# Mode-power tokens through one attention layer and one merged feed-forward layer

A Trainium2 kernel in raw Bass, and a series of changes to it. Each change is traced through the code, then its result is given.

A first block builds the power tables and the weights, and splits each weight into a high and a low part. A second block then runs `step(i, u)` on five engines for i from -1 to 17, over 17 token groups, the CLS group first. In step i the engines load group i + 1, attend over group i and run the feed-forward of group i - 1; `hw`, `hh`, `hl` and `htok` come in pairs chosen by the parity `u`. Each product takes 24 matmuls, `hh` times both weight parts and then `hl` times the high part, into `Q` or `F`, while `T` holds scores and then tokens and `HT` holds transposes. Semaphores that rise by a fixed amount per step order the engines, and most waits name the count for their own i.

## The inputs

The reference program's inputs, by name, type and shape:

~~~text
x: float32 [32, 64, 64, 2]
cls_tok: float32 [1, 1, 1024]
L0_tok_A_abslog: float32 [64, 64]
L0_tok_A_phase: float32 [64, 64]
L0_attn_Wq: float32 [1024, 32, 32]
L0_attn_bq: float32 [32, 32]
L0_attn_Wk: float32 [1024, 32, 8]
L0_attn_bk: float32 [32, 8]
L0_attn_Wv: float32 [1024, 32, 8]
L0_attn_bv: float32 [32, 8]
L0_ffn_W: float32 [1024, 1024]
L0_ffn_bias: float32 [1024]
L0_ffn_A: float32 [16, 16, 1024]
L0_ffn_Bf: float32 [16, 1024, 16]
L0_ffn_coeffs: float32 [16]
L0_ffn_scales: float32 [16]
~~~

## The kernel

This version passes the check below. Parts that the changes do not touch are left out, as marked.

~~~python
from contextlib import ExitStack
import concourse.bass as bass
import numpy as np
from concourse import mybir
ALU = mybir.AluOpType
ACT = mybir.ActivationFunctionType
AX_X = mybir.AxisListType.X
F32 = mybir.dt.float32
F32R = mybir.dt.float32r
P = 128
C, H, N, L = 32, 64, 64, 1024
K = L // P
R, S, B = 4, 4, 8
D, G, J = 32, 8, 4
QK = 2 * G * D
QKV = 3 * G * D
ER = 256
GROUPS = 1 + H // R
GV = G + 1
EPS = 1e-5
T_B1, T_B2, T_AR, T_AI, T_ALL = 0, 16, 32, 40, 48
Z_B, Z_A, Z_V, Z_ALL = 0, 16, 24, 32
HALVES = 2
RING = 4
RING = 4
LORA_BANKS = 3
F_LO_POOL = 3
W_PARTS = ["keys and values, 0", "keys and values, 1", "queries"]
WEIGHT_ORDER = [0, 1, 2, 3, 4, *W_PARTS[:2], 5, W_PARTS[2], 6, 7]
F1_FIRST, F1_SECOND = 5, 2 * K + 2
C_ID, C_PERM, C_MV, C_MQ, C_MK, C_POW = 0, 128, 256, 260, 264, 268
C_OFF = C_POW + Z_ALL
C_ALL = C_OFF + 1
ROUND = 1.5 * 2.0 ** 23
INV_HI = float(np.floor(2.0 ** 14 / (2 * np.pi)) / 2.0 ** 14)
INV_LO = float(1 / (2 * np.pi) - INV_HI)
TWO_PI = 6.283185
def constants():
    c = np.zeros((P, C_ALL), np.float32)
    p = np.arange(P)
    c[p, C_ID + p] = 1
    r, s, b = p // 32, p % 32 // 8, p % 8
    c[32 * s + 4 * b + r, C_PERM + p] = 1
    c[p, C_MV + p // 32] = 1
    c[p, C_MQ + p % 16 // 4] = 1
    c[p, C_MK + p % 4] = 1
    c[:, C_POW + Z_B:C_POW + Z_A] = 8 * np.arange(16)
    c[:, C_POW + Z_A:C_POW + Z_V] = 128 * np.arange(8)
    c[:, C_POW + Z_V:C_POW + Z_ALL] = np.arange(8)
    c[:N, C_OFF] = 0.25
    return c
def part_maps():
    m = np.zeros((P, 5, P), np.float32)
    n = np.arange(N)
    for i, ((top, top_sign), (low, low_sign)) in enumerate([
            ((1, -1), (0, 1)), ((0, 1), (0, 1)), ((1, 1), (1, 1)), ((0, 1), (1, -1)), ((1, -1), (0, -1))]):
        m[N * top + n, i, n] = top_sign
        m[N * low + n, i, N + n] = low_sign
    return m
class Chain:
    def __init__(self, eng, sem):
        self.eng, self.sem, self.n, self.past = eng, sem, 0, 0
    def __call__(self, ins):
        self.n += 1
        ins.then_inc(self.sem, 1)
        self.eng.wait_ge(self.sem, self.past + self.n)
    def enter(self, i, per_pass):
        self.past, self.at, self.per_pass = i * per_pass, self.n, per_pass
    def leave(self, passes):
        assert self.n - self.at == self.per_pass, (self.n - self.at, self.per_pass)
        self.n, self.past = self.at + passes * self.per_pass, 0
def tower(nc, x, modes, cls, wq, wkv, bq, bkv, wt, fbias, fa, fb, gates, const, maps, out):
    ctx = ExitStack()
    with ctx:
        sem = lambda name: ctx.enter_context(nc.semaphore(name))
        def sb(name, shape, dt=F32, into=ctx):
            return into.enter_context(nc.sbuf_tensor(name, shape, dt))
        with ExitStack() as under_wh:
            ring = sb("ring", [P, RING, L], F32, under_wh)
            part = sb("part", [P, 5, P], F32, under_wh)
            bq_raw = sb("bq_raw", [P, L], F32, under_wh)
        wh = sb("wh", [P, K, QKV], F32R)
        with ExitStack() as under_wl:
            wsum = sb("wsum", [P, K, QKV], F32, under_wl)
        wl = sb("wl", [P, K, QKV], F32R)
        fh = sb("fh", [P, K, L], F32R)
        with ExitStack() as under_fl:
# ... lines 88 to 92 left out
        qkv_bias, ffn_bias = sb("qkv_bias", [P, QKV]), sb("ffn_bias", [P, L])
        clst = sb("clst", [P, K])
        stat = sb("stat", [P, 16])
        half = sb("half", [P, 1])
# ... lines 97 to 101 left out
        T = ctx.enter_context(nc.psum_tensor("T", [P, L], F32))
        Q = ctx.enter_context(nc.psum_tensor("Q", [P, L], F32))
        HT = ctx.enter_context(nc.psum_tensor("HT", [P, L], F32))
        F = ctx.enter_context(nc.psum_tensor("F", [P, L], F32))
        O = F[:, 0:B * R * GV].rearrange("p (b r g) -> p b r g", b=B, r=R)
        OTOK = F[:, 512:768]
        OT = F[:, 768:1024].rearrange("p (q n) -> p q n", q=2)
        scratch = [nc.dram_tensor(f"qk_scratch{i}", (2, G, P, D), F32, kind="Internal").ap()
                   for i in range(2)]
        with ExitStack() as early:
# ... lines 112 to 140 left out
            GD = G * D
            halves = [slice(H // HALVES * i, H // HALVES * (i + 1)) for i in range(HALVES)]
            w_parts = [(slice(0, K // 2), slice(GD, QKV)), (slice(K // 2, K), slice(GD, QKV)), (slice(0, K), slice(0, GD))]
            with nc.Block() as block:
                @block.sync
                def _(sp):
# ... lines 147 to 157 left out
                    for k in range(K):
                        if k >= RING:
                            sp.wait_ge(wq_summed, k - RING + 1)
                        sp.dma_start(ring[:, k % RING, :], wq.rearrange("(a k) n -> a k n", k=K)[:, k, :]).then_inc(wq_in[k % RING], 16)
                    sp.dma_start(clst[:, :], cls.rearrange("(a k) -> a k", k=K)).then_inc(small_in, 16)
                    sp.dma_start(bq_raw[:, :], bq.partition_broadcast(P)).then_inc(small_in, 16)
                    sp.dma_start(qkv_bias[:, GD:], bkv.partition_broadcast(P)).then_inc(small_in, 16)
                    sp.dma_start(ffn_bias[:, :], fbias.partition_broadcast(P)).then_inc(small_in, 16)
                @block.gpsimd
                def _(pool):
# ... lines 168 to 183 left out
                    pool.wait_ge(ksum_hi_ready, 1)
                    g.tensor_tensor(ksum_lo[:, :], ksum[:, 0, :], ksum_hi[:, :].bitcast(F32), ALU.subtract).then_inc(ksum_split, 1)
                    pool.wait_ge(wkv_in, 16)
                    pool.wait_ge(args_ready, HALVES)
# ... lines 188 to 209 left out
                @block.scalar
                def _(act):
                    for i, hs in enumerate(halves):
                        act.wait_ge(args_ready, i + 1)
                        nc.scalar.activation(arg[:, hs, :], arg[:, hs, :], ACT.Sin, scale=TWO_PI).then_inc(sines_done, 1)
                    for i, hs in enumerate(halves):
                        act.wait_ge(mags_ready, i + 1)
                        nc.scalar.activation(mag[:, hs, :], mag[:, hs, :], ACT.Exp).then_inc(mags_done, 1)
                    act.wait_ge(ksum_ready, 1)
                    nc.scalar.activation(ksum_hi[:, :], ksum[:, 0, :], ACT.Copy).then_inc(ksum_hi_ready, 1)
                    act.wait_ge(mags_done, HALVES)
                    act.wait_ge(base_ready, 1)
                    act.wait_ge(mapped, 1)
                    nc.scalar.activation(vv, F[:, :].rearrange("p (i h b) -> p i h b", i=2, h=H), ACT.Copy).then_inc(v_copied, 1)
                    act.wait_ge(mapped, 2)
                    nc.scalar.activation(z[:, :, :], F[:, :].rearrange("p (i n) -> p i n", i=2)[:, :, 0:H], ACT.Copy).then_inc(z_copied, 1)
                    act.wait_ge(mapped, 3)
                    nc.scalar.activation(tab[:, :, T_B2:T_AR], F[:, :].rearrange("p (h b) -> p h b", h=H), ACT.Copy).then_inc(swapped_copied, 1)
                    act.wait_ge(mapped, 4)
                    nc.scalar.activation(tab[:, :, T_AR:].rearrange("p h (i a) -> p i h a", i=2),
                                         F[:, :].rearrange("p (i h a) -> p i h a", i=2, h=H), ACT.Copy).then_inc(parts_copied, 1)
                    for n in WEIGHT_ORDER:
                        if isinstance(n, str):
                            i = W_PARTS.index(n)
                            ks, at = w_parts[i]
                            act.wait_ge(centred, i + 1)
                            act.wait_ge(wq_summed, K + 1)
                            nc.scalar.activation(wh[:, ks, at], wsum[:, ks, at], ACT.Copy).then_inc(w_hi_done, 1)
                        else:
                            act.wait_ge(merged, n + 1)
                            nc.scalar.activation(fh[:, n, :], stage[:, n, :], ACT.Copy).then_inc(f_hi_done, 1)
                @block.tensor
                def _(pe):
                    mm = nc.tensor.matmul
                    def experts(k):
                        for o in range(2):
                            for q in range(2):
                                m = mm(banks[k % LORA_BANKS][:, 512 * o:512 * o + 512], lora_a[:, q, P * k:P * k + P],
                                       lora_b[:, q, 512 * o:512 * o + 512], start=(q == 0), stop=False)
                    def less_mean(k):
                        for o in range(2):
                            for n, t in enumerate((ksum_hi, ksum_lo)):
                                m = mm(banks[k % LORA_BANKS][:, 512 * o:512 * o + 512], minus[:, :], t[:, 512 * o:512 * o + 512],
                                       start=False, stop=(n == 1))
                        m.then_inc(lora_done, 1)
                    def to_parts(which, powers):
                        for o in range(2):
                            src = powers(o)
                            m = mm(F[:, 512 * o:512 * o + int(np.prod(src.shape[1:]))], part[:, which[o], :], src, start=True, stop=True)
                        m.then_inc(mapped, 1)
# ... lines 260 to 292 left out
                def _(dve):
# ... lines 294 to 317 left out
                    for q in range(2):
                        v.tensor_scalar(lora_a[:, q, :], lora_a[:, q, :], gate[:, 4 + q:5 + q], gate[:, q:q + 1],
                                        ALU.subtract, ALU.mult).then_inc(lora_scaled, 1)
                    off = cst[:, C_OFF:C_OFF + 1]
                    power = cst[:, C_POW:C_POW + Z_ALL].unsqueeze(1).to_broadcast([P, H // HALVES, Z_ALL])
                    for i, hs in enumerate(halves):
# ... lines 324 to 329 left out
                        link(v.tensor_scalar(a, t, ROUND, ROUND, ALU.add, ALU.subtract))
                        v.tensor_tensor(a, t, a, ALU.subtract).then_inc(args_ready, 1)
                    dve.wait_ge(wt_in[1], 16)
                    tt(ksum[:, 1, :], stage[:, K // 2, :], stage[:, K // 2 + 1, :], ALU.add)
# ... lines 334 to 343 left out
                    def sum_wq(k):
                        dve.wait_ge(wq_in[k % RING], 16 * (k // RING + 1))
                        v.tensor_reduce(wsum[:, k, 0:GD], ring[:, k % RING, :].rearrange("p (n j) -> p n j", j=J),
                                        AX_X, ALU.add).then_inc(wq_summed, 1)
                    def merge(k):
                        dve.wait_ge(lora_done, k + 1)
                        v.tensor_tensor(stage[:, k, :], stage[:, k, :], banks[k % LORA_BANKS][:, :], ALU.add).then_inc(merged, 1)
                    def f_lo(k):
                        dve.wait_ge(f_hi_done, k + 1)
                        link(v.tensor_tensor(fl[:, k, :], stage[:, k, :], fh[:, k, :].bitcast(F32), ALU.subtract))
                    def centre(i):
                        ks, at = w_parts[i]
                        dve.wait_ge(kv_mean if i < 2 else q_mean, 1)
                        mean = F[:, at.start - GD:at.stop - GD] if i < 2 else F[:, 2 * GD:3 * GD]
                        w = wsum[:, ks, at]
                        v.tensor_tensor(w, w, mean.unsqueeze(1).to_broadcast(list(w.shape)), ALU.subtract).then_inc(centred, 1)
                    for k in range(RING):
                        sum_wq(k)
# ... lines 362 to 416 left out
        E = sb("E", [P, L])
        ET = sb("ET", [P, B * S, D])
        QA, KB = sb("QA", [P, B, R, D]), sb("KB", [P, B, S, D])
        qkc = sb("qkc", [P, 2, B, D])
        qk, vt = sb("qk", [P, QK]), sb("vt", [P, G, 32])
        VB = sb("VB", [P, B * S, R, GV])
# ... lines 423 to 428 left out
        names = """x_in term_ready powers_ready q_ready tok_done hi_done whole_done lo_done trans_done htok_ready
                 var1_ready rs1_ready qk_done qk_evac v_done vt_ready vb_ready qk_written qk_in
                 kb_ready qb_ready s_done sub_done exp_done et_ready o_done ot_ready ott_done
                 c_ready hi2_done lo2_done otok_read var2_ready h2b_ready f0_done f1_done y0_done y_ready
                 y_out filled dve_passed sp_passed dve_chain act_chain pool_chain""".split()
        s = {n: sem(n) for n in names}
        LAST = GROUPS - 1
        FIRST, PASSES = 3, (LAST - 4) // 2
        def parts(i):
            if not isinstance(i, int):
                return True, True, True, True
            return i >= 1, 0 <= i <= LAST, i < LAST, i + 1 < LAST
        def at_least(i, n):
            return not isinstance(i, int) or i >= n
        def steps(eng, step, chain=None, per_pass=0):
            for i in range(-1, FIRST):
                step(i, i % 2)
            with eng.Fori(0, PASSES) as n:
                if chain:
                    chain.enter(n, per_pass)
                for m in range(2):
                    step(2 * n + (FIRST + m), (FIRST + m) % 2)
            if chain:
                chain.leave(PASSES)
            for i in range(FIRST + 2 * PASSES, LAST + 2):
                step(i, i % 2)
        with nc.Block() as block:
            @block.sync
            def _(sp):
                def wait(name, count):
                    sp.wait_ge(s[name], count)
                    sp.sem_inc(s["sp_passed"])
                def step(i, u):
                    ffn, attend, load, ahead = parts(i)
                    if ahead:
                        if at_least(i, 0):
                            wait("powers_ready", i + 1)
                            wait("term_ready", i + 1)
                        for half_ in range(2):
                            sp.dma_start(xc[N * half_:N * half_ + N, :, :], x[:, :, bass.ds((i + 1) * (R * C), R * C)]).then_inc(s["x_in"], 16)
                    if ffn:
                        wait("y_ready", i)
                        for r in range(R):
                            if isinstance(i, int) and i == 1:
                                n = C // R
                                sp.dma_start(out[n * r:n * r + n, 0, :], E[n * r:n * r + n, :]).then_inc(s["y_out"], 16)
                            else:
                                sp.dma_start(out[:, bass.ds((i - 2) * R + (1 + r), 1), :].rearrange("c o n -> c (o n)"),
                                             E[C * r:C * r + C, :]).then_inc(s["y_out"], 16)
                    if load:
                        wait("qk_evac", i + 2)
                        if at_least(i, 1):
                            wait("qk_in", 16 * i)
                        sp.dma_start(scratch[1 - u].rearrange("i g t d -> t (i g) d"),
                                     qk[:, :].rearrange("p (i d) -> p i d", d=D)).then_inc(s["qk_written"], 16)
                        wait("qk_written", 16 * (i + 2))
                        if at_least(i, 0):
                            wait("qb_ready", i + 1)
                            wait("kb_ready", i + 1)
                        sp.dma_start(qkc[:, :, :, :].rearrange("p i b d -> p i (b d)"),
                                     scratch[1 - u].rearrange("i g (rs b) d -> (g rs) i (b d)", b=B)).then_inc(s["qk_in"], 16)
                steps(sp, step)
                sp.wait_ge(s["y_out"], 64 * GROUPS)
            @block.gpsimd
            def _(pool):
                g = nc.gpsimd
                link = Chain(pool, s["pool_chain"])
                g.tensor_copy(VB[:, :, :, G], mask_v.unsqueeze(1).to_broadcast([P, B * S, R])).then_inc(s["filled"], 1)
                def step(i, u):
                    ffn, attend, load, ahead = parts(i)
                    if ahead:
                        p4 = bass.ds((i + 1) * R, R)
                        pool.wait_ge(s["x_in"], 32 * (i + 2))
                        if at_least(i, 0):
                            pool.wait_ge(s["powers_ready"], i + 1)
                        g.tensor_tensor(pt[:, :, :, :], xi.unsqueeze(2).to_broadcast([P, R, K, C]),
                                        u2[:, p4, :].unsqueeze(3).to_broadcast([P, R, K, C]), ALU.mult).then_inc(s["term_ready"], 1)
                    if load:
                        pool.wait_ge(s["var1_ready"], i + 2)
                        g.tensor_tensor(rs1, var1, half[:, :], ALU.pow).then_inc(s["rs1_ready"], 1)
                    if ahead:
                        if at_least(i, 0):
                            pool.wait_ge(s["tok_done"], i + 1)
                        pool.wait_ge(s["powers_ready"], i + 2)
                        big = lambda at: tab[:, p4, at:at + 8].unsqueeze(3).to_broadcast([P, R, 8, 16])
                        low = lambda at: tab[:, p4, at:at + 16].unsqueeze(2).to_broadcast([P, R, 8, 16])
                        link(g.tensor_tensor(qm[:, :, :, :], big(T_AR), low(T_B1), ALU.mult))
                        link(g.tensor_tensor(qt, big(T_AI), low(T_B2), ALU.mult))
                        g.tensor_tensor(qm[:, :, :, :], qm[:, :, :, :], qt, ALU.add).then_inc(s["q_ready"], 1)
                        pool.wait_ge(s["q_ready"], i + 2)
                    if load:
                        pool.wait_ge(s["qk_in"], 16 * (i + 2))
                        if at_least(i, 0):
                            pool.wait_ge(s["s_done"], i + 1)
                        g.tensor_tensor(QA[:, :, :, :], qkc[:, 0, :, :].unsqueeze(2).to_broadcast([P, B, R, D]),
                                        mask_q.unsqueeze(1).unsqueeze(3).to_broadcast([P, B, R, D]), ALU.mult).then_inc(s["qb_ready"], 1)
                    if attend:
                        pool.wait_ge(s["var2_ready"], i + 1)
                        link(g.tensor_tensor(rs2, var2, half[:, :], ALU.pow))
                        t = htok[u][:, :, :].rearrange("p k a -> p (k a)")
                        g.tensor_tensor(t, t, ffn_bias[:, :], ALU.add).then_inc(s["h2b_ready"], 1)
                steps(pool, step, link, 2 * 3)
            @block.scalar
            def _(act):
                a_ = nc.scalar
                link = Chain(act, s["act_chain"])
                def step(i, u):
                    ffn, attend, load, ahead = parts(i)
                    if attend:
                        act.wait_ge(s["sub_done"], i + 1)
                        a_.activation(E[:, :], E[:, :], ACT.Exp, scale=float(D ** -0.5)).then_inc(s["exp_done"], 1)
                    if load:
                        if at_least(i, 0):
                            act.wait_ge(s["tok_done"], i + 1)
                            out_, src = (hw[1 - u][:, :, :].rearrange("p k (r c) -> p r k c", r=R),
                                         T[:, :].rearrange("p (r k c) -> p r k c", r=R, k=K))
                        else:
                            out_, src = hw[1 - u][:, :, :], clst[:, :].unsqueeze(2).to_broadcast([P, K, P])
                        if at_least(i, 1):
                            act.wait_ge(s["lo2_done"], i)
                        a_.activation(out_, src, ACT.Copy).then_inc(s["whole_done"], 1)
                        act.wait_ge(s["whole_done"], i + 2)
                        a_.activation(hh[1 - u][:, :, :], hw[1 - u][:, :, :], ACT.Copy).then_inc(s["hi_done"], 1)
                        act.wait_ge(s["trans_done"], i + 2)
                        if at_least(i, 1):
                            act.wait_ge(s["y_ready"], i)
                        a_.activation(htok[1 - u][:, :, :].rearrange("p k a -> p (k a)"), HT[:, :], ACT.Copy).then_inc(s["htok_ready"], 1)
                    if attend:
                        act.wait_ge(s["c_ready"], i + 1)
                        a_.activation(hh[u][:, :, :], hw[u][:, :, :], ACT.Copy).then_inc(s["hi2_done"], 1)
                    if load:
                        act.wait_ge(s["qk_in"], 16 * (i + 2))
                        if at_least(i, 0):
                            act.wait_ge(s["s_done"], i + 1)
                        for q in range(S):
                            m = a_.activation(KB[:, :, q, :], qkc[:, 1, :, :], ACT.Copy, scale=mask_k[:, q:q + 1])
                            if q < S - 1:
                                link(m)
                        m.then_inc(s["kb_ready"], 1)
                        act.wait_ge(s["vt_ready"], i + 2)
                        act.wait_ge(s["filled"], 1)
                        if at_least(i, 0):
                            act.wait_ge(s["o_done"], i + 1)
                        for r in range(R):
                            m = a_.activation(VB[:, :, r, 0:G], vt[:, :, :].rearrange("p g n -> p n g"), ACT.Copy, scale=mask_v[:, r:r + 1])
                            if r < R - 1:
                                link(m)
                        m.then_inc(s["vb_ready"], 1)
                steps(act, step, link, 2 * 6)
            @block.tensor
            def _(pe):
                mm = nc.tensor.matmul
                def passes(dst, u, hi, lo, cols):
                    of = [(hh[u], k, w) for k in range(K) for w in (hi, lo)] + [(hl[u], k, hi) for k in range(K)]
                    return [lambda n=n, a=a, k=k, w=w: mm(dst, a[:, k, :], w[:, k, cols], start=(n == 0), stop=(n == 3 * K - 1))
                            for n, (a, k, w) in enumerate(of)]
                def run(group):
                    for one in group:
                        m = one()
                    return m
                def step(i, u):
                    ffn, attend, load, ahead = parts(i)
                    if ffn:
                        f0 = passes(F[:, 0:512], 1 - u, fh, fl, slice(0, 512))
                        f1 = passes(F[:, 512:1024], 1 - u, fh, fl, slice(512, 1024))
                        pe.wait_ge(s["hi2_done"], i)
                        run(f0[:2 * K])
                        pe.wait_ge(s["lo2_done"], i)
                        run(f0[2 * K:]).then_inc(s["f0_done"], 1)
                        pe.wait_ge(s["otok_read"], i)
                        run(f1[:F1_FIRST])
                    if attend:
                        pe.wait_ge(s["qb_ready"], i + 1)
                        pe.wait_ge(s["kb_ready"], i + 1)
                        for b in range(B):
                            m = mm(T[:, P * b:P * b + P], QA[:, b, :, :].rearrange("p r d -> p (r d)"),
                                   KB[:, b, :, :].rearrange("p s e -> p (s e)"), start=True, stop=True)
                        m.then_inc(s["s_done"], 1)
                    if ffn:
                        run(f1[F1_FIRST:F1_SECOND])
                    if load and at_least(i, 0):
                        pe.wait_ge(s["powers_ready"], i + 1)
                        pe.wait_ge(s["q_ready"], i + 1)
                        pe.wait_ge(s["sub_done"], i + 1)
                        for r in range(R):
                            m = mm(T[:, 256 * r:256 * r + 256], qm[:, r, :, :].rearrange("p a b -> p (a b)"),
                                   pm[:, r, :, :].rearrange("p k c -> p (k c)"), start=True, stop=True)
                        m.then_inc(s["tok_done"], 1)
                    if ffn:
                        run(f1[F1_SECOND:]).then_inc(s["f1_done"], 1)
                    if load:
                        pe.wait_ge(s["whole_done"], i + 2)
                        if at_least(i, 0):
                            pe.wait_ge(s["htok_ready"], i + 1)
                        for k in range(K):
                            m = nc.tensor.transpose(HT[:, P * k:P * k + P], hw[1 - u][:, k, :], ident)
                        m.then_inc(s["trans_done"], 1)
                        queries = passes(Q[:, 0:QK], 1 - u, wh, wl, slice(0, QK))
                        pe.wait_ge(s["hi_done"], i + 2)
                        if at_least(i, 0):
                            pe.wait_ge(s["qk_evac"], i + 1)
                        run(queries[:2 * K])
                    if attend:
                        pe.wait_ge(s["et_ready"], i + 1)
                        pe.wait_ge(s["vb_ready"], i + 1)
                        if ffn:
                            pe.wait_ge(s["y0_done"], i)
                        for n in range(B * S):
                            b, q = n // S, n % S
                            m = mm(O[32 * q:32 * q + 32, b, :, :].rearrange("p r g -> p (r g)"),
                                   ET[:, n, :], VB[:, B * q + b, :, :].rearrange("p r g -> p (r g)"), start=True, stop=True)
                        m.then_inc(s["o_done"], 1)
                    if load:
                        pe.wait_ge(s["lo_done"], i + 2)
                        run(queries[2 * K:]).then_inc(s["qk_done"], 1)
                    if attend:
                        pe.wait_ge(s["ot_ready"], i + 1)
                        if ffn:
                            pe.wait_ge(s["y_ready"], i)
                        mm(OTOK[:, :], perm, ot[:, :], start=True, stop=True)
                        for q in range(2):
                            m = mm(OT[:, q, :], ot[:, P * q:P * q + P], perm, start=True, stop=True)
                        m.then_inc(s["ott_done"], 1)
                    if load:
                        if at_least(i, 0):
                            pe.wait_ge(s["vt_ready"], i + 1)
                        run(passes(Q[:, QK:QKV], 1 - u, wh, wl, slice(QK, QKV))).then_inc(s["v_done"], 1)
                steps(pe, step)
            @block.vector
            def _(dve):
                v = nc.vector
                link = Chain(dve, s["dve_chain"])
                tt = lambda o, a, b, op: link(v.tensor_tensor(o, a, b, op))
                def signal(ins, name, count):
                    ins.then_inc(s[name], 1)
                    dve.wait_ge(s[name], count)
                def variance(t, stats, mv, var, name, count):
                    for n in range(2):
                        link(v.bn_stats(stats[:, 6 * n:6 * n + 6], t[:, 4 * n:4 * n + 4, :].rearrange("p k a -> p (k a)")))
                    dve.sem_inc(s["dve_passed"])
                    link(v.bn_aggr(mv[:, :], stats))
                    signal(v.tensor_scalar(var, mv[:, 1:2], EPS, None, ALU.add), name, count)
                def step(i, u):
                    ffn, attend, load, ahead = parts(i)
                    def rows(n):
                        at = slice(512 * n, 512 * n + 512)
                        return v.scalar_tensor_tensor(
                            E[:, at].rearrange("p (a k) -> p a k", k=K), F[:, at].rearrange("p (a k) -> p a k", k=K), rs2,
                            htok[1 - u][:, :, 64 * n:64 * n + 64].rearrange("p k a -> p a k"), ALU.mult, ALU.add)
                    if at_least(i, 2):
                        dve.wait_ge(s["y_out"], 64 * (i - 1))
                    if attend:
                        dve.wait_ge(s["s_done"], i + 1)
                        sc = T[:, :].rearrange("p (n e) -> p n e", e=D)
                        link(v.tensor_reduce(mx[:, :], sc, AX_X, ALU.max))
                        signal(v.tensor_tensor(E[:, :].rearrange("p (n e) -> p n e", e=D), sc,
                                               mx[:, :].unsqueeze(2).to_broadcast([P, B * S, D]), ALU.subtract), "sub_done", i + 1)
                    if attend:
                        dve.wait_ge(s["exp_done"], i + 1)
                        signal(v.transpose(ET[:, :, :].rearrange("p n d -> p (n d)"), E[:, :]), "et_ready", i + 1)
                    if load:
                        dve.wait_ge(s["hi_done"], i + 2)
                        if ffn:
                            dve.wait_ge(s["f1_done"], i)
                        signal(v.tensor_tensor(hl[1 - u][:, :, :], hw[1 - u][:, :, :], hh[1 - u][:, :, :].bitcast(F32), ALU.subtract),
                               "lo_done", i + 2)
                    if ffn:
                        dve.wait_ge(s["f0_done"], i)
                        dve.wait_ge(s["h2b_ready"], i)
                        signal(rows(0), "y0_done", i)
                        dve.wait_ge(s["f1_done"], i)
                        signal(rows(1), "y_ready", i)
                    if ahead:
                        dve.wait_ge(s["x_in"], 32 * (i + 2))
                        if at_least(i, 0):
                            dve.wait_ge(s["tok_done"], i + 1)
                        tt(pm[:, :, :, :], xr.unsqueeze(2).to_broadcast([P, R, K, C]),
                           u1[:, bass.ds((i + 1) * R, R), :].unsqueeze(3).to_broadcast([P, R, K, C]), ALU.mult)
                        dve.wait_ge(s["term_ready"], i + 2)
                        signal(v.tensor_tensor(pm[:, :, :, :], pm[:, :, :, :], pt[:, :, :, :], ALU.add), "powers_ready", i + 2)
                    if load:
                        dve.wait_ge(s["htok_ready"], i + 2)
                        if at_least(i, 0):
                            dve.wait_ge(s["rs1_ready"], i + 1)
                        variance(htok[1 - u], bn[:, 0, :], mv1, var1, "var1_ready", i + 2)
                    if attend:
                        dve.wait_ge(s["o_done"], i + 1)
                        link(v.reciprocal(rden[:, :].rearrange("p (b r) -> p b r", b=B), O[:, :, :, G]))
                        flat = F[:, 0:B * R * GV].rearrange("p (n g) -> p g n", g=GV)[:, 0:G, :]
                        tt(on[:, :, :], flat, rden[:, :].unsqueeze(1).to_broadcast([P, G, 32]), ALU.mult)
                        if at_least(i, 1):
                            dve.wait_ge(s["ott_done"], i)
                        signal(v.transpose(ot[:, :].rearrange("p (q d gh) -> p gh q d", q=2, gh=4),
                                           on[:, :, :].rearrange("p (gh q) n -> p gh q n", q=2)), "ot_ready", i + 1)
                    if load:
                        dve.wait_ge(s["rs1_ready"], i + 2)
                        dve.wait_ge(s["qk_done"], i + 2)
                        if at_least(i, 0):
                            dve.wait_ge(s["qk_written"], 16 * (i + 1))
                        signal(v.scalar_tensor_tensor(qk[:, :], Q[:, 0:QK], rs1, qkv_bias[:, 0:QK], ALU.mult, ALU.add), "qk_evac", i + 2)
                    if attend:
                        dve.wait_ge(s["ott_done"], i + 1)
                        c = hw[u][:, :, :].rearrange("p (q m) n -> p q m n", q=2)
                        signal(v.tensor_tensor(c, c, OT[:, :, :].unsqueeze(2).to_broadcast([P, 2, J, P]), ALU.add), "c_ready", i + 1)
                        t = htok[u]
                        c = t[:, :, :].rearrange("p (q m) a -> p q m a", q=2)
                        signal(v.tensor_tensor(c, c, OTOK.rearrange("p (q a) -> p q a", q=2).unsqueeze(2).to_broadcast([P, 2, J, P]),
                                               ALU.add), "otok_read", i + 1)
                        dve.wait_ge(s["hi2_done"], i + 1)
                        signal(v.tensor_tensor(hl[u][:, :, :], hw[u][:, :, :], hh[u][:, :, :].bitcast(F32), ALU.subtract), "lo2_done", i + 1)
                    if load:
                        dve.wait_ge(s["v_done"], i + 2)
                        link(v.scalar_tensor_tensor(vs, Q[:, QK:QKV], rs1, qkv_bias[:, QK:QKV], ALU.mult, ALU.add))
                        if at_least(i, 0):
                            dve.wait_ge(s["vb_ready"], i + 1)
                        signal(v.transpose(vt[:, :, :].rearrange("p g n -> p (g n)"), vs), "vt_ready", i + 2)
                    if attend:
                        if at_least(i, 1):
                            dve.wait_ge(s["h2b_ready"], i)
                        variance(t, bn[:, 1, :], mv2, var2, "var2_ready", i + 1)
                steps(dve, step, link, 2 * 11)
def kernel(x, cls_tok, L0_tok_A_abslog, L0_tok_A_phase, L0_attn_Wq, L0_attn_bq, L0_attn_Wk, L0_attn_bk,
# ... lines 751 to 753 left out
    def by_group(w):
        w = np.asarray(w)
        w = w.reshape(*w.shape[:-1], G, w.shape[-1] // G)
        w = np.moveaxis(w, -2, -3)
        return w.reshape(*w.shape[:-3], -1)
    chunked = lambda w: np.moveaxis(w.reshape(*w.shape[:-1], P, K), -1, -2).reshape(*w.shape[:-1], L)
    arrays = {
        "x": np.ascontiguousarray(np.transpose(np.asarray(x), (2, 3, 1, 0)).reshape(N, 2, H * C)),
# ... lines 762 to 777 left out
    ins = [nc.dram_tensor(f"in_{n}", a.shape, mybir.dt.from_np(a.dtype), kind="ExternalInput").ap()
           for n, a in arrays.items()]
    y = nc.dram_tensor("out_rows", (C, H + 1, L), F32, kind="ExternalOutput").ap()
# ... lines 781 to 784 left out
~~~

## The check

Each version is built for the chip and then run in the instruction-level simulator with its race detector on. The run must end, and the outputs must be finite and agree with the reference within bounds. A version can fail by a data race (a PSUM bank conflict among them), a semaphore race, a deadlock, NaN or inf, wrong values, a read of memory that it has not written, or a refusal by the build. The simulator fills memory that was never written with NaN and refuses most reads of bytes that still belong to an earlier tile.

## Change 1, to the kernel above

~~~diff
--- before.py
+++ after.py
@@ -27,7 +27,7 @@
 F_LO_POOL = 3
 W_PARTS = ["keys and values, 0", "keys and values, 1", "queries"]
 WEIGHT_ORDER = [0, 1, 2, 3, 4, *W_PARTS[:2], 5, W_PARTS[2], 6, 7]
-F1_FIRST, F1_SECOND = 5, 2 * K + 2
+F1_FIRST, F1_SECOND, QK_FIRST = 5, 2 * K + 2, 8
 C_ID, C_PERM, C_MV, C_MQ, C_MK, C_POW = 0, 128, 256, 260, 264, 268
 C_OFF = C_POW + Z_ALL
 C_ALL = C_OFF + 1
@@ -540,15 +540,15 @@
                     if load:
                         if at_least(i, 0):
                             act.wait_ge(s["tok_done"], i + 1)
-                            out_, src = (hw[1 - u][:, :, :].rearrange("p k (r c) -> p r k c", r=R),
-                                         T[:, :].rearrange("p (r k c) -> p r k c", r=R, k=K))
+                            spread = lambda t: t[:, :, :].rearrange("p k (r c) -> p r k c", r=R)
+                            src = T[:, :].rearrange("p (r k c) -> p r k c", r=R, k=K)
                         else:
-                            out_, src = hw[1 - u][:, :, :], clst[:, :].unsqueeze(2).to_broadcast([P, K, P])
+                            spread = lambda t: t[:, :, :]
+                            src = clst[:, :].unsqueeze(2).to_broadcast([P, K, P])
+                        a_.activation(spread(hh[1 - u]), src, ACT.Copy).then_inc(s["hi_done"], 1)
                         if at_least(i, 1):
                             act.wait_ge(s["lo2_done"], i)
-                        a_.activation(out_, src, ACT.Copy).then_inc(s["whole_done"], 1)
-                        act.wait_ge(s["whole_done"], i + 2)
-                        a_.activation(hh[1 - u][:, :, :], hw[1 - u][:, :, :], ACT.Copy).then_inc(s["hi_done"], 1)
+                        a_.activation(spread(hw[1 - u]), src, ACT.Copy).then_inc(s["whole_done"], 1)
                         act.wait_ge(s["trans_done"], i + 2)
                         if at_least(i, 1):
                             act.wait_ge(s["y_ready"], i)
@@ -617,17 +617,17 @@
                     if ffn:
                         run(f1[F1_SECOND:]).then_inc(s["f1_done"], 1)
                     if load:
+                        queries = passes(Q[:, 0:QK], 1 - u, wh, wl, slice(0, QK))
+                        pe.wait_ge(s["hi_done"], i + 2)
+                        if at_least(i, 0):
+                            pe.wait_ge(s["qk_evac"], i + 1)
+                        run(queries[:QK_FIRST])
                         pe.wait_ge(s["whole_done"], i + 2)
                         if at_least(i, 0):
                             pe.wait_ge(s["htok_ready"], i + 1)
                         for k in range(K):
                             m = nc.tensor.transpose(HT[:, P * k:P * k + P], hw[1 - u][:, k, :], ident)
                         m.then_inc(s["trans_done"], 1)
-                        queries = passes(Q[:, 0:QK], 1 - u, wh, wl, slice(0, QK))
-                        pe.wait_ge(s["hi_done"], i + 2)
-                        if at_least(i, 0):
-                            pe.wait_ge(s["qk_evac"], i + 1)
-                        run(queries[:2 * K])
                     if attend:
                         pe.wait_ge(s["et_ready"], i + 1)
                         pe.wait_ge(s["vb_ready"], i + 1)
@@ -639,6 +639,7 @@
                                    ET[:, n, :], VB[:, B * q + b, :, :].rearrange("p r g -> p (r g)"), start=True, stop=True)
                         m.then_inc(s["o_done"], 1)
                     if load:
+                        run(queries[QK_FIRST:2 * K])
                         pe.wait_ge(s["lo_done"], i + 2)
                         run(queries[2 * K:]).then_inc(s["qk_done"], 1)
                     if attend:
@@ -686,12 +687,18 @@
                     if attend:
                         dve.wait_ge(s["exp_done"], i + 1)
                         signal(v.transpose(ET[:, :, :].rearrange("p n d -> p (n d)"), E[:, :]), "et_ready", i + 1)
-                    if load:
+                    if load and at_least(i, 0):
+                        dve.wait_ge(s["tok_done"], i + 1)
                         dve.wait_ge(s["hi_done"], i + 2)
                         if ffn:
                             dve.wait_ge(s["f1_done"], i)
-                        signal(v.tensor_tensor(hl[1 - u][:, :, :], hw[1 - u][:, :, :], hh[1 - u][:, :, :].bitcast(F32), ALU.subtract),
-                               "lo_done", i + 2)
+                        spread = lambda t: t[:, :, :].rearrange("p k (r c) -> p r k c", r=R)
+                        signal(v.tensor_tensor(spread(hl[1 - u]), T[:, :].rearrange("p (r k c) -> p r k c", r=R, k=K),
+                                               spread(hh[1 - u]).bitcast(F32), ALU.subtract), "lo_done", i + 2)
+                    elif load:
+                        dve.wait_ge(s["hi_done"], 1)
+                        signal(v.tensor_tensor(hl[1 - u][:, :, :], clst[:, :].unsqueeze(2).to_broadcast([P, K, P]),
+                                               hh[1 - u][:, :, :].bitcast(F32), ALU.subtract), "lo_done", 1)
                     if ffn:
                         dve.wait_ge(s["f0_done"], i)
                         dve.wait_ge(s["h2b_ready"], i)
~~~

ACT now fills `hh[1 - u]` from its source before `hw[1 - u]`, DVE subtracts `hh[1 - u]` from `T` or `clst`, and PE splits the query matmuls around the transposes and the `O` matmuls. Two things are to be checked: whether all earlier readers of `hh[1 - u]` have finished before ACT's write ahead of the `lo2_done` wait, and whether `T` stays unchanged until both `whole_done` and `lo_done`.

At step i, `hh[1 - u]` still serves group i - 1. DVE reads it for `lo2_done` in step i - 1, and PE reads it in step i through entries 0 to 15 of `f0` and `f1`. PE waits for `lo2_done` at i and issues `f1[:18]` before the matmul that signals `tok_done`; matmuls complete in program order. ACT's write waits for `tok_done` at i + 1, so those reads are over.

`T` is next written by the scores of step i + 1, after PE's step i waits for `whole_done` and `lo_done` at i + 2. Its contents stay.

Two engines can read it at once, however. `T` spans two 2 KiB banks on 128 partitions. At step 0 ACT copies `T` into `hh[1]`, raising `hi_done` to 2, then copies `T` into `hw[1]`; the `lo2_done` wait needs i of 1 or more. DVE's subtraction waits for `tok_done` at 1 and `hi_done` at 2, which leaves ACT's second read uncovered. The Trainium skill's page "PSUM — Partial Sum Buffer" counts two reads of one bank and quadrant as a collision that returns wrong data.

Verdict: it fails with a data race.

Result: the version failed with a data race.

~~~text
PsumBankConflict: PSUM bank conflict (core 0): DVE READ(T) and the earlier Activation READ(T) both use PSUM bank 0, partitions 0-31, and nothing orders them: the earlier instruction is Activation instruction #34 and engine DVE is only synchronized with Activation instructions through #33. Two engines may not access one 2048-byte PSUM bank within the same 32-partition quadrant at the same time, reads included and whether or not their bytes overlap (here partitions 0-127 on Activation and 0-127 on DVE): the bank is one single-ported RAM per partition and the hardware does not arbitrate. On trn2 the NEFF runs to completion and NRT reports TRAINIUM_NC_ERROR_TYPE_PSUM_COLLISION (NRT_EXEC_COMPLETED_WITH_ERR, code 1004), a colliding read can return corrupted data and a colliding Activation or DVE write is mostly dropped; measured for every pairing of a PE write, an Activation read or write and a DVE read or write in one block, clean across quadrants and across banks. Order the two with a semaphore wait, or put them on different banks. (neuron-cc's scheduler fences such pairs, in a pass concourse does not run; Tile serializes the accesses to each PSUM bank.)
[cut]
~~~

## Change 2, to the kernel above

~~~diff
--- before.py
+++ after.py
@@ -690,8 +690,13 @@
                         dve.wait_ge(s["hi_done"], i + 2)
                         if ffn:
                             dve.wait_ge(s["f1_done"], i)
-                        signal(v.tensor_tensor(hl[1 - u][:, :, :], hw[1 - u][:, :, :], hh[1 - u][:, :, :].bitcast(F32), ALU.subtract),
-                               "lo_done", i + 2)
+                        spread = lambda t: t[:, :, :].rearrange("p k (r c) -> p r k c", r=R)
+                        signal(v.tensor_tensor(spread(hl[1 - u]), T[:, :].rearrange("p (r k c) -> p r k c", r=R, k=K),
+                                               spread(hh[1 - u]).bitcast(F32), ALU.subtract), "lo_done", i + 2)
+                    elif load:
+                        dve.wait_ge(s["hi_done"], 1)
+                        signal(v.tensor_tensor(hl[1 - u][:, :, :], clst[:, :].unsqueeze(2).to_broadcast([P, K, P]),
+                                               hh[1 - u][:, :, :].bitcast(F32), ALU.subtract), "lo_done", 1)
                     if ffn:
                         dve.wait_ge(s["f0_done"], i)
                         dve.wait_ge(s["h2b_ready"], i)
~~~

The change makes DVE compute `hl[1 - u]` from `T` instead of `hw[1 - u]` under `if load:`, and adds an `elif load:` branch that uses `clst`. Two things are to be checked: whether `T` stays unchanged from `tok_done` until `lo_done`, and whether step -1 subtracts `hh[1 - u]` from the same values that ACT copied into `hw[1 - u]`.

From step 0 on, ACT copies `T` into `hw[1 - u]` after `tok_done`, waits for `whole_done` at i + 2 and then signals `hi_done`. DVE waits for `hi_done` at i + 2, so its read of `T` follows ACT's. PE writes `T` next with the scores of step i + 1, and its step i wait for `lo_done` at i + 2 stands before them. Both copies split `T` as `(r k c)`, so for these steps `hl[1 - u]` gets the same values as from `hw[1 - u]`.

The condition above the new lines is still `if load:`, and `elif load:` tests the same value, so that branch is never taken. At step -1 ACT fills `hw[0]` from `clst` and `hh[0]` from `hw[0]`. PE's token matmuls need `at_least(i, 0)` and its score matmuls need `attend`, so `T` then holds bytes left from before this block.

DVE stores `T` minus `hh[0]` in `hl[0]`. The 24 query matmuls then sum to `T` times the high weights plus `hh[0]` times the low ones. The CLS group's queries, keys and values are wrong, while every semaphore count is met.

Verdict: it gives wrong values.

Result: the version gave wrong values.

~~~text
output 0 (32, 65, 1024): relative error 7.407e-02 (under 2e-2 is asked for); farthest at (10, 0, 370): 1.932677149772644 for -1.4075517654418945
~~~

## Change 3, to the kernel above

~~~diff
--- before.py
+++ after.py
@@ -27,7 +27,7 @@
 F_LO_POOL = 3
 W_PARTS = ["keys and values, 0", "keys and values, 1", "queries"]
 WEIGHT_ORDER = [0, 1, 2, 3, 4, *W_PARTS[:2], 5, W_PARTS[2], 6, 7]
-F1_FIRST, F1_SECOND = 5, 2 * K + 2
+F1_FIRST, F1_SECOND, QK_FIRST = 5, 2 * K + 2, 8
 C_ID, C_PERM, C_MV, C_MQ, C_MK, C_POW = 0, 128, 256, 260, 264, 268
 C_OFF = C_POW + Z_ALL
 C_ALL = C_OFF + 1
@@ -617,17 +617,17 @@
                     if ffn:
                         run(f1[F1_SECOND:]).then_inc(s["f1_done"], 1)
                     if load:
+                        queries = passes(Q[:, 0:QK], 1 - u, wh, wl, slice(0, QK))
+                        pe.wait_ge(s["hi_done"], i + 2)
+                        if at_least(i, 0):
+                            pe.wait_ge(s["qk_evac"], i + 1)
+                        run(queries[:QK_FIRST])
                         pe.wait_ge(s["whole_done"], i + 2)
                         if at_least(i, 0):
                             pe.wait_ge(s["htok_ready"], i + 1)
                         for k in range(K):
                             m = nc.tensor.transpose(HT[:, P * k:P * k + P], hw[1 - u][:, k, :], ident)
                         m.then_inc(s["trans_done"], 1)
-                        queries = passes(Q[:, 0:QK], 1 - u, wh, wl, slice(0, QK))
-                        pe.wait_ge(s["hi_done"], i + 2)
-                        if at_least(i, 0):
-                            pe.wait_ge(s["qk_evac"], i + 1)
-                        run(queries[:2 * K])
                     if attend:
                         pe.wait_ge(s["et_ready"], i + 1)
                         pe.wait_ge(s["vb_ready"], i + 1)
@@ -639,6 +639,7 @@
                                    ET[:, n, :], VB[:, B * q + b, :, :].rearrange("p r g -> p (r g)"), start=True, stop=True)
                         m.then_inc(s["o_done"], 1)
                     if load:
+                        run(queries[QK_FIRST:2 * K])
                         pe.wait_ge(s["lo_done"], i + 2)
                         run(queries[2 * K:]).then_inc(s["qk_done"], 1)
                     if attend:
@@ -686,12 +687,18 @@
                     if attend:
                         dve.wait_ge(s["exp_done"], i + 1)
                         signal(v.transpose(ET[:, :, :].rearrange("p n d -> p (n d)"), E[:, :]), "et_ready", i + 1)
-                    if load:
+                    if load and at_least(i, 0):
+                        dve.wait_ge(s["tok_done"], i + 1)
                         dve.wait_ge(s["hi_done"], i + 2)
                         if ffn:
                             dve.wait_ge(s["f1_done"], i)
-                        signal(v.tensor_tensor(hl[1 - u][:, :, :], hw[1 - u][:, :, :], hh[1 - u][:, :, :].bitcast(F32), ALU.subtract),
-                               "lo_done", i + 2)
+                        spread = lambda t: t[:, :, :].rearrange("p k (r c) -> p r k c", r=R)
+                        signal(v.tensor_tensor(spread(hl[1 - u]), T[:, :].rearrange("p (r k c) -> p r k c", r=R, k=K),
+                                               spread(hh[1 - u]).bitcast(F32), ALU.subtract), "lo_done", i + 2)
+                    elif load:
+                        dve.wait_ge(s["hi_done"], 1)
+                        signal(v.tensor_tensor(hl[1 - u][:, :, :], clst[:, :].unsqueeze(2).to_broadcast([P, K, P]),
+                                               hh[1 - u][:, :, :].bitcast(F32), ALU.subtract), "lo_done", 1)
                     if ffn:
                         dve.wait_ge(s["f0_done"], i)
                         dve.wait_ge(s["h2b_ready"], i)
~~~

PE now runs the first `QK_FIRST` query matmuls before the transposes and the rest of the first `2 * K` after the `O` matmuls, while DVE computes `hl[1 - u]` from `T` or `clst`. Two things are to be checked: whether the accumulation in `Q[:, 0:QK]` survives the matmuls placed between its parts, and whether PE leaves `T` unchanged until DVE's subtraction has read it.

`Q[:, 0:QK]` is 512 fp32 columns, one 2 KiB bank. `queries` has 24 matmuls, started by index 0 and stopped by index 23, run as 0 to 7, 8 to 15 and 16 to 23. Between them come transposes into `HT` and `O` matmuls into `F`, which lie in other banks. The Trainium skill's page "PSUM — Partial Sum Buffer" limits what a starting matmul clears to its own bank, so the partial sum survives. The `qk_evac` wait at i + 1 still precedes index 0. ACT signals `hi_done` before it waits for `trans_done`, so the earlier `hi_done` wait closes no circle.

From step 0 on, ACT waits for `whole_done`, its read of `T`, before the copy that signals `hi_done`; DVE waits for `hi_done` at i + 2 and so reads `T` alone. `tok_done` at i + 1 needs `sub_done`, which DVE signals earlier in the step. PE writes `T` again in step i + 1, behind its step i wait for `lo_done` at i + 2.

At step -1 the `elif load:` branch is taken. It subtracts from `clst`, the source of `hw[0]`, and raises `lo_done` to the 1 that PE awaits.

Verdict: it passes the check.

Result: the version passed the check.
